# A change to a kernel

A Trainium2 kernel in raw Bass. Each change is traced through the code before it is run; then its result is given, and at the end why.

## The inputs

From the reference program:

~~~python
kernel_name = 'mk_gnn_preln_d2_gnn_r8_2e2e8d'
~~~

The reference program's inputs, by name, type and shape:

~~~text
x: float32 [6250, 160]
src: int32 [200000]
dst: int32 [200000]
edge_attr_3: float32 [200000, 3]
edge_attr_4: float32 [200000, 4]
edge_attr_64: float32 [200000, 64]
node_vec1: float32 [6250, 1]
L0_gnn_W_skip0: float32 [64, 96]
L0_gnn_W_skip1: float32 [32, 32]
L0_gnn_W_nl0: float32 [64, 64]
L0_gnn_W_nl1: float32 [32, 32]
L0_gnn_W_fc1: float32 [64, 64]
L0_gnn_W_fc2: float32 [64, 224]
L0_gnn_W_out_s: float32 [96, 96]
L0_gnn_W_out_v: float32 [128, 32]
L1_gnn_lin1_ws: float32 [64, 64]
L1_gnn_lin1_wv: float32 [32, 32]
L1_gnn_fc_w1: float32 [64, 64]
L1_gnn_fc_w2: float32 [64, 224]
L1_gnn_sc_ws: float32 [64, 96]
L1_gnn_sc_wv: float32 [32, 32]
L1_gnn_lin2_ws: float32 [96, 96]
L1_gnn_lin2_wv: float32 [128, 32]
~~~

## The kernel

This version passes the check below. Parts that the changes do not touch are left out, as marked.

~~~python
import numpy as np
import concourse.bass as bass
from concourse import mybir
from contextlib import ExitStack
FP32 = mybir.dt.float32
INT32 = mybir.dt.int32
ALU = mybir.AluOpType
ACT = mybir.ActivationFunctionType
AX = mybir.AxisListType
P = 125
NODES = 6250
EDGES = 200000
S_CH, V_CH = 64, 32
CH = S_CH + 3 * V_CH
# ... lines 15 to 17 left out
G = 8
GROUPS = EDGES // (P * G)
HID = 64
WCOLS = 224
MSG = 96 + 3 * 128
# ... lines 23 to 28 stand in the diff
ACC_ROWS = NODES + 2 * P
LANES = 128
WINDOW = 128
ZERO_PARTS = 6
ZERO_COLS = ACC_ROWS // P * OUT // ZERO_PARTS
MAPS = CH + OUT
# ... lines 35 to 37 left out
def bc(ap, axis, n):
    ap = ap.unsqueeze(axis)
    shape = list(ap.shape)
    shape[axis] = n
    return ap.to_broadcast(shape)
def due(n, least=1):
    return not isinstance(n, int) or n >= least
def loop(engine, first, end, body, peel=1):
    for i in range(first, first + peel):
        body(i)
    with engine.Fori(first + peel, end) as i:
        body(i)
def exists(i):
    return not isinstance(i, int) or i >= 0
class Phase:
    pass
def allocate(nc, ctx):
    k = Phase()
    def sb(name, shape, dt=FP32):
        return ctx.enter_context(nc.sbuf_tensor(name, shape, dt))
# ... lines 58 to 64 stand in the diff
    k.iota_row = sb("iota_row", [128, WINDOW])
    k.base = sb("base", [128, GROUPS])
    k.base_i = sb("base_i", [128, GROUPS], INT32)
    k.near_i = sb("near_i", [128, GROUPS, 2], INT32)
    k.near_rows = sb("near_rows", [128, GROUPS])
    k.moved = sb("moved", [128, GROUPS])
    k.narrow = sb("narrow", [128, 1], INT32)
# ... lines 72 to 79 left out
    k.banks = [ctx.enter_context(nc.psum_tensor(f"bank{n}", [128, BANK], FP32)) for n in range(8)]
    k.table = [nc.dram_tensor(f"table{l}", [NODES, CH], FP32).ap() for l in (0, 1)]
    k.x1 = nc.dram_tensor("x1", [P, NT * CH], FP32).ap()
    k.spans = nc.dram_tensor("spans", [GROUPS // 2, 8], FP32).ap()
    k.rhat = nc.dram_tensor("rhat", [P, GROUPS * G * 3], FP32).ap()
    k.acc = [[nc.dram_tensor(f"acc{l}_{n}", [ACC_ROWS, OUT], FP32).ap() for n in range(ACCS)]
# ... lines 86 to 90 left out
def zero_past_nodes(engine, k, layer):
    rows = k.acc[layer][0][NODES:ACC_ROWS, :].rearrange("(p t) c -> p (t c)", p=P)
    engine.dma_start(rows, k.zero[:, 0:2 * OUT]).then_inc(k.zeroed[layer], 16)
ZEROINGS = (ACCS - 1) * ZERO_PARTS + 1
def setup_phase(nc, k, w, ea3, attr, dst_col):
    ctx = ExitStack()
    with ctx:
        def sb(name, shape, dt=FP32):
            return ctx.enter_context(nc.sbuf_tensor(name, shape, dt))
        def sem(name):
            return ctx.enter_context(nc.semaphore(name))
# ... lines 102 to 108 left out
        PART = GROUPS // 2
        dst = sb("dst", [P, GROUPS, G], INT32)
        ends_p = sb("ends_p", [P, 8, PART])
        ends = sb("ends", [PART, 8])
        ends_row = sb("ends_row", [128, PART, 8])
# ... lines 114 to 119 left out
        iota_m = sb("iota_m", [128, 1])
        step = sb("step", [128, GROUPS])
        least_step = sb("least_step", [128, 1])
        fits = sb("fits", [128, 1])
# ... lines 124 to 136 stand in the diff
        def _(sp):
# ... lines 138 to 146 stand in the diff
                for to, of in (
                    (a[0:64, 0:64], w[l]["lin_s"]), (a[0:64, 128:224], w[l]["skip_s"]),
                    (a[64:96, 64:96], w[l]["lin_v"]), (a[96:128, 96:128], w[l]["lin_v"]),
# ... lines 150 to 159 left out
                ):
                    sp.dma_start(to, of).then_inc(s_weights, 16)
                    n += 1
                for half in (0, 64):
                    for to, of, size in ((W_SS, 0, 64), (W_SV, 64, 64), (W_VV, 128, 32),
                                         (W_DOT, 160, 32), (W_CROSS, 192, 32)):
                        sp.dma_start(fc2[half:half + 64, to:to + size],
                                     w[l]["fc2"][:, of:of + size]).then_inc(s_weights, 16)
                        n += 1
            sp.wait_ge(s_ends, 8)
            sp.dma_start(k.spans, ends[:, :]).then_inc(s_spans, 16)
# ... lines 171 to 196 stand in the diff
            for c in range(CHUNKS):
                act.wait_ge(s_sum, c + 1)
                if c:
# ... lines 200 to 202 left out
        def _(pe):
            pe.wait_ge(s_mask, 5)
            pe.wait_ge(s_ends_p, 8)
            for c in range(8):
                nc.tensor.transpose(k.banks[c][0:PART, 0:P], ends_p[:, c, :], k.ident[0:P, 0:P]).then_inc(s_ends_ps, 1)
        @block.vector
        def _(dve):
            nc.vector.memset(k.zero[:, :], 0.0)
            dve.wait_ge(s_dst, 16)
            halves_of = dst[:, :, :].rearrange("p g (h j) -> p (g h) j", h=2)
            for c in range(8):
                lo = PART * (c % 4)
                nc.vector.tensor_reduce(ends_p[:, c, :], halves_of[:, lo:lo + PART, :], AX.X,
                                        ALU.min if c < 4 else ALU.max).then_inc(s_ends_p, 1)
            for l in (0, 1):
                for weights in (k.maps_a[l], k.maps_b[l], k.fc1[l], k.map_q[l], k.map_yz[l]):
                    last = nc.vector.memset(weights[:, :], 0.0)
            last.then_inc(s_cleared, 1)
            steps = 0
            for c in range(CHUNKS):
                v = ea[:, c, :].rearrange("p (e i) -> p e i", i=3)
                dve.wait_ge(s_ea[c], 16)
                nc.vector.tensor_tensor(sq[:, :], ea[:, c, :], ea[:, c, :], ALU.mult).then_inc(s_step, 1)
                dve.wait_ge(s_step, 2 * c + 1)
                nc.vector.tensor_reduce(ss[:, :], sq[:, :].rearrange("p (e i) -> p e i", i=3), AX.X,
                                        ALU.add).then_inc(s_sum, 1)
                dve.wait_ge(s_norm, c + 1)
                nc.vector.reciprocal(inv[:, :], nrm[:, :]).then_inc(s_step, 1)
                dve.wait_ge(s_step, 2 * c + 2)
# ... lines 232 to 244 stand in the diff
            def parts(x):
                return x.rearrange("p (e g) -> p e g", e=4)
            def near_parts(x):
                return x.rearrange("p (e g h) -> p e g h", e=4, h=2)
            nc.vector.tensor_scalar(iota_m[0:NEAR, :], iota_p[0:NEAR, :], 0.0, None, ALU.add)
            nc.vector.tensor_scalar(iota_m[NEAR:128, :], iota_p[NEAR:128, :], -float(NEAR), None,
                                    ALU.add).then_inc(s_last, 1)
            nc.vector.tensor_tensor(parts(k.base[:, :]), least[:, :, :, 0], least[:, :, :, 1], ALU.min)
# ... lines 253 to 257 left out
            dve.wait_ge(s_last, 2)
            for h in (0, 1):
                rows = slice(NEAR * h, NEAR * (h + 1))
                last = nc.vector.tensor_scalar(parts(k.near_rows[rows, :]), least[rows, :, :, h],
                                               float(NODES - NEAR), iota_m[rows, 0:1], ALU.min, ALU.add)
            last.then_inc(s_last, 1)
            dve.wait_ge(s_last, 3)
            nc.vector.tensor_tensor(span[:, :], greatest_of[:, :], k.base[:, :], ALU.subtract)
            nc.vector.tensor_reduce(near_widest[:, :], near_span[:, :], AX.X, ALU.max).then_inc(s_last, 1)
            dve.wait_ge(s_last, 4)
# ... lines 268 to 271 left out
            nc.vector.tensor_reduce(widest[:, :], span[:, :], AX.X, ALU.max).then_inc(s_last, 1)
            dve.wait_ge(s_last, 5)
            nc.vector.tensor_scalar(k.moved[:, :], step[:, :], -1.0, iota_p[:, 0:1], ALU.mult, ALU.add)
            nc.vector.tensor_reduce(least_step[:, :], step[:, :], AX.X, ALU.min)
            nc.vector.scalar_tensor_tensor(fits[:, :], widest[:, :], float(WINDOW), near_fits[:, :], ALU.is_lt,
                                           ALU.mult).then_inc(s_last, 1)
            dve.wait_ge(s_last, 6)
            nc.vector.scalar_tensor_tensor(k.narrow[:, :], least_step[:, :], 0.0, fits[:, :], ALU.is_ge, ALU.mult)
            dve.wait_ge(s_weights, 16 * n_weights)
# ... lines 281 to 300 left out
def node_phase(nc, k, phase, x_in, x_out):
    combine, project = phase > 0, phase < 2
    ctx = ExitStack()
    with ctx:
        def sb(name, shape, dt=FP32):
            return ctx.enter_context(nc.sbuf_tensor(f"nodes{phase}_{name}", shape, dt))
        def sem(name):
            return ctx.enter_context(nc.semaphore(f"n{phase}_{name}"))
# ... lines 309 to 328 left out
        if project:
            std_ready, table_stored, skip_stored = sem("std_ready"), sem("table_stored"), sem("skip_stored")
            transposed, hT_ready, mapped, maps_ready = (
                sem("transposed"), sem("hT_ready"), sem("mapped"), sem("maps_ready"))
        last = phase - 1
# ... lines 334 to 352 left out
        def _(sp):
            def program(copies):
                def load(n, b):
                    sp.dma_start(x[b][:, :, :].rearrange("p t c -> p (t c)"),
                                 x_in[:, bass.ds(n * (NB * CH), NB * CH)]).then_inc(in_dma[b], 16)
                    for a in range(copies):
                        sums = k.acc[last][a][0:NODES, :].rearrange("(p t) c -> p (t c)", p=P)
# ... lines 360 to 375 left out
        def _(dve):
            def program(copies):
                def both(i):
                    for b in (0, 1):
# ... lines 380 to 382 left out
                        if combine:
# ... lines 384 to 400 left out
                            for c in range(3):
                                lo = S_CH + V_CH * c
                                ins = nc.vector.tensor_tensor(
# ... lines 404 to 438 left out
        def _(act):
# ... lines 440 to 448 left out
            def maps_out(n):
# ... lines 450 to 453 left out
                for t in range(NB):
# ... lines 455 to 458 left out
                    if phase == 1:
                        by_node = k.attr_c[:, bass.ds(n * NB + t, 1)]
                        nc.scalar.activation(maps[:, t, 0:128], bank[0:P, 0:128], ACT.Copy, scale=by_node)
                        nc.scalar.activation(maps[:, t, 128:CH], bank[0:P, MAPS_A:MAPS_A + V_CH], ACT.Copy,
                                             scale=by_node)
# ... lines 464 to 502 left out
        if project:
            @block.tensor
            def _(pe):
                def step(n):
# ... lines 507 to 509 left out
                    for t in range(NB):
# ... lines 511 to 513 left out
                        ins = nc.tensor.transpose(k.banks[bank][0:V_CH, col:col + P], h[:, t, 128:CH],
                                                  k.ident[0:P, 0:P])
                    ins.then_inc(transposed, 1)
# ... lines 517 to 519 left out
                    for t in range(NB):
                        bank = k.banks[3 + t]
                        nc.tensor.matmul(bank[0:P, 0:MAPS_A], hT_a[:, t, :], maps_a[:, :], start=True, stop=True)
                        nc.tensor.matmul(bank[0:P, MAPS_A:MAPS], hT_b[:, t, :], maps_b[:, :], start=True,
                                         stop=True).then_inc(mapped, 1)
                loop(pe, 0, STEPS, step)
def edge_phase(nc, k, layer, ef, idx, idx_rows, keycol, keys, vec, e0=None):
    ctx = ExitStack()
    with ctx:
        def sb(name, shape, dt=FP32):
            return ctx.enter_context(nc.sbuf_tensor(f"e{layer}_{name}", shape, dt))
        def two(name, shape, dt=FP32):
            return [sb(f"{name}{b}", shape, dt) for b in (0, 1)]
        def sem(name):
            return ctx.enter_context(nc.semaphore(f"e{layer}_{name}"))
        def sems(name, n=2):
            return [sem(f"{name}{m}") for m in range(n)]
        ef_in = two("ef", [128, 4 * P])
        idx_in = two("idx", [LANES, G], INT32)
        key_in = two("key", [P, G], INT32)
        keyrow = two("keyrow", [P, G, P], INT32)
        vec_in = two("vec", [P, G, 3])
        hid = two("hid", [128, 4 * P])
        wts = two("wts", [P, G, WCOLS])
        xg = two("xg", [LANES, G, CH])
        msg = two("msg", [P, G, MSG])
        same_in = two("same", [P, G, WINDOW])
        slot = two("slot", [LANES, G], INT32)
        outs = two("outs", [LANES, G, OUT])
        if layer == 1:
            e0_all = sb("e0_all", [P, GROUPS * G])
        qs = two("q", [P, G, S_CH])
        y = sb("y", [P, G, 3, V_CH])
# ... lines 553 to 563 stand in the diff
        by_e = sb("by_e", [P, G, 3, V_CH])
        if layer == 0:
            hot = two("hot", [2 * NEAR, G // 2 * P])
            xw = two("xw", [2 * NEAR, CH])
            row_of = two("row_of", [2 * NEAR, G // 2 * P], INT32)
        fc1, fc2 = k.fc1[layer], k.fc2[layer]
        out_s, out_v = k.out_s[layer], k.out_v[layer]
        same = [x[:, :, :].rearrange("p g e -> p (g e)")[:, 0:G * P].rearrange("p (g e) -> p g e", e=P)
                for x in same_in]
        agg_sb = two("agg_sb", [128, MSG])
        winT = two("winT", [128, 4, WINDOW])
        win_outs = two("win_outs", [WINDOW, OUT])
        moved_in = two("moved_in", [WINDOW, WINDOW])
        relative = sb("relative", [P, G])
        hid_ps = k.banks[0]
        w_ps, turned_ps, mapped_ps, sums_ps, x_ps = k.banks[1:3], k.banks[3:5], k.banks[5], k.banks[6], k.banks[7]
        agg_ps = k.banks[3:5]
        win_T_ps, win_out_ps = k.banks[5], k.banks[6]
        indexed, features, loaded, gathered = sems("indexed"), sems("features"), sems("loaded"), sems("gathered")
        keyed = sems("keyed")
# ... lines 584 to 590 stand in the diff
        if layer == 0:
            hot_ready = sem("hot_ready")
            x_psum, x_ready = sem("x_psum"), sem("x_ready")
            rows_in, window_in = sems("rows_in"), sems("window_in")
        added = [sems(f"added{b}_", G) for b in (0, 1)]
        passed, went_on, lanes_set = sem("passed"), sem("went_on"), sem("lanes_set")
        win_added = [added[0][0], added[1][0]]
        win_agg = [added[0][1], added[1][1]]
        moved_ready = added[0][2]
        summed = [added[0][3], added[1][3]]
        q_ready, spread = slotted, finished
        if layer == 1:
            e0_in = sem("e0_in")
        level, side_level = sem("level"), sem("side_level")
        LAST = GROUPS // 2 - 1
# ... lines 606 to 614 left out
        def pair(i, b, q):
            return i * 8 + (4 * b + q)
        def rounds(i, b, r):
            return (i * 2 + b) * len(X_ROUNDS) + r
        def before(i, b):
            return (i, 0) if b else (i - 1, 1)
        @block.sync
        def _(sp):
            def program(x_window, windowed):
                def load_early(i, b):
                    g = i * 2 + b
                    if not x_window:
                        if due(i):
                            sp.wait_ge(gathered[b], i * (16 * G))
                        sp.dma_start(idx_in[b][0:P, :], idx[:, bass.ds(g * G, G)]).then_inc(indexed[b], 16)
                    if due(i):
                        sp.wait_ge(hid_psum[b], i)
                    sp.dma_start(ef_in[b][:, :], ef[bass.ds(g * 128, 128), :]).then_inc(features[b], 16)
                def load_vectors(i, b):
                    g = i * 2 + b
                    if windowed:
                        if due(i):
                            sp.wait_ge(messages[b], i)
                        sp.dma_start(key_in[b][:, :], keycol[:, bass.ds(g * G, G)]).then_inc(keyed[b], 16)
                        if due(i):
                            sp.wait_ge(spread, i * 2 + (b - 1))
# ... lines 641 to 647 stand in the diff
                    g, b = i * 2 + (b - 1), 1 - b
# ... lines 649 to 655 stand in the diff
                    if due(i):
                        sp.wait_ge(hot_ready, i * 2 + (b - 1))
                    for h in (0, 1):
                        lo = h * (G // 2 * P)
# ... lines 660 to 662 left out
                def load_window(i, b):
                    if due(i):
                        sp.wait_ge(x_psum, (i * 2 + (b - 1)) * len(X_ROUNDS))
                        sp.sem_inc(went_on, 1)
                    for h in (0, 1):
                        first = sp.value_load(k.near_i[0:1, bass.ds(i * 2 + b, 1), h:h + 1]
                                              .rearrange("p g h -> p (g h)"), min_val=0, max_val=NODES - NEAR)
                        sp.dma_start(xw[b][h * NEAR:(h + 1) * NEAR, :],
                                     k.table[layer][bass.ds(first, NEAR), :]).then_inc(window_in[b], 16)
                def store_window(i, b):
                    sp.wait_ge(sums_ready, i * 2 + (b + 1))
# ... lines 674 to 679 left out
                    first = sp.value_load(k.base_i[0:1, bass.ds(i * 2 + b, 1)], min_val=0, max_val=NODES - 1)
# ... lines 681 to 712 left out
                if windowed:
# ... lines 714 to 716 left out
                    for b in (0, 1):
                        sp.wait_ge(win_added[b], (LAST + 1) * 16)
# ... lines 719 to 722 left out
        def _(pool):
            def program(x_window, windowed):
# ... lines 725 to 728 left out
                def before_gathers(i, b):
                    pool.wait_ge(indexed[b], (i + 1) * 16)
                    if due(i):
                        pool.wait_ge(messages[b], i)
                    pool.sem_inc(passed, 1)
                def scatter(i, b, j):
                    if isinstance(i, int) and i + b + j == 0:
# ... lines 736 to 743 stand in the diff
                        pool.wait_ge(added[0][j + G - ACCS], (i + 1) * 16)
                    else:
                        if due(i):
                            pool.wait_ge(added[1][j + G - ACCS], i * 16)
                    pool.sem_inc(passed, 1)
                    pool.indirect_dma_start(k.acc[layer][j % ACCS],
                                            bass.IndirectOffsetOnAxis(ap=slot[b][:, j:j + 1], axis=0),
                                            outs[b][:, j, :], None, compute_op=ALU.add).then_inc(added[b][j], 16)
# ... lines 752 to 776 left out
                for b in (0, 1):
                    for j in range(G):
                        pool.wait_ge(added[b][j], (LAST + 1) * 16)
            choose(pool, program)
        @block.tensor
        def _(pe):
            def program(x_window, windowed):
# ... lines 784 to 799 left out
                def weights(i, b, q):
# ... lines 801 to 826 left out
                def turn(i, b, q):
                    if q == 0:
                        pe.wait_ge(messages[b], i + 1)
                    if due(i) or b or q:
                        pe.wait_ge(turned_ready, pair(i, b, q) * 2)
                    for j in (0, 1):
                        for c, (lo, size) in enumerate(((0, 96), (96, 128), (224, 128))):
                            ins = nc.tensor.transpose(turned_ps[j][0:size, c * P:(c + 1) * P],
                                                      msg[b][:, 2 * q + j, lo:lo + size], k.ident[0:P, 0:P])
                        ins.then_inc(turned_psum, 1)
                def map_pair(i, b, q):
                    pe.wait_ge(turned_ready, pair(i, b, q) * 2 + 2)
                    if due(i) or b or q:
                        pe.wait_ge(mapped_ready, pair(i, b, q))
                    for j in (0, 1):
# ... lines 842 to 845 left out
                        ins = nc.tensor.matmul(to[:, 160:224], turned[j][:, 2, :], k.map_yz[layer][:, :],
                                               start=True, stop=True)
                    ins.then_inc(mapped_psum, 1)
                def sum_pair(i, b, q):
                    if q == 0:
                        pe.wait_ge(finished, i * 2 + (b + 1))
# ... lines 852 to 859 stand in the diff
                    if j == 0:
                        pe.wait_ge(messages[b], i + 1)
                        pe.wait_ge(spread, i * 2 + (b + 1))
                        if due(i):
                            pe.wait_ge(win_agg[b], i)
                    ins = nc.tensor.matmul(agg_ps[b][:, 0:MSG], same_in[b][:, j, :], msg[b][:, j, :],
                                           start=j == 0, stop=j == G - 1)
                    if j == G - 1:
                        ins.then_inc(summed[b], 1)
                def transposes(i, b):
                    pe.wait_ge(win_agg[b], i + 1)
                    if due(i) or b:
                        pe.wait_ge(turned_ready, i * 2 + b)
                    for c in range(4):
                        lo = 0 if c == 0 else 96 + 128 * (c - 1)
                        ins = nc.tensor.transpose(win_T_ps[:, c * WINDOW:(c + 1) * WINDOW],
                                                  agg_sb[b][:, lo:lo + 128], k.ident[:, :])
                    ins.then_inc(turned_psum, 1)
                def map_window(i, b):
                    pe.wait_ge(turned_ready, i * 2 + (b + 1))
                    if due(i) or b:
                        pe.wait_ge(sums_ready, i * 2 + b)
# ... lines 882 to 888 left out
                    for c in range(3):
                        lo = 96 + V_CH * c
                        ins = nc.tensor.matmul(win_out_ps[:, lo:lo + V_CH], winT[b][:, 1 + c, :], out_v[:, :],
                                               start=False, stop=c == 2)
                    ins.then_inc(sums_psum, 1)
                def windows(i, b, next_weights):
                    last = before(i, b)
# ... lines 896 to 903 left out
                def pairs(i, b, next_hidden, next_weights):
                    one = before(i, b)
                    two = before(*one)
                    for q in range(4):
                        last = (i, b, q - 1) if q else (*one, 3)
# ... lines 909 to 926 left out
                def slot(i, b, ahead_too=True):
# ... lines 928 to 953 left out
        def _(act):
            def program(x_window, windowed):
                def hidden(i, b):
# ... lines 957 to 959 left out
                    else:
                        nc.scalar.activation(hid[b][:, :], hid_ps[:, 0:4 * P], ACT.Silu,
                                             scale=HID ** -0.5).then_inc(hid_ready[b], 1)
                def weights(i, b, q):
# ... lines 964 to 967 left out
                    first = 2 * q if x_window else G // 2 * (q % 2) + 2 * (q // 2)
                    to = wts[b][:, first:first + 2, :]
                    of = w_ps[q % 2][0:P, 0:2 * WCOLS].rearrange("p (j w) -> p j w", j=2)
                    if layer == 1:
                        for j in (0, 1):
                            nc.scalar.activation(to[:, j, 0:W_SV], of[:, j, 0:W_SV], ACT.Copy,
                                                 scale=e0_all[:, bass.ds((i * 2 + b) * G + (first + j), 1)])
                        to, of = to[:, :, W_SV:WCOLS], of[:, :, W_SV:WCOLS]
                    nc.scalar.activation(to, of, ACT.Copy).then_inc(w_ready[q % 2], 1)
                def spread_q(i, b, tiles):
                    if 0 in tiles:
                        act.wait_ge(q_ready, i * 2 + (b + 1))
                    for j in tiles:
                        for c in range(3):
                            lo = 96 + 128 * c
                            ins = nc.scalar.activation(msg[b][:, j, lo:lo + S_CH], qs[b][:, j, :], ACT.Copy,
                                                       scale=vec_in[b][:, j, c:c + 1])
                    if G - 1 in tiles:
                        ins.then_inc(spread, 1)
                def x_out(i, b, r):
                    tiles = X_ROUNDS[r]
                    act.wait_ge(x_psum, rounds(i, b, r) + 1)
                    nc.scalar.activation(xg[b][0:P, tiles[0]:tiles[-1] + 1, :].rearrange("p j c -> p (j c)"),
                                         x_ps[0:P, 0:len(tiles) * CH], ACT.Copy).then_inc(x_ready, 1)
                def turned_out(i, b, q):
                    if due(i) or b or q:
                        act.wait_ge(mapped_psum, pair(i, b, q))
                    for j in (0, 1):
                        act.wait_ge(turned_psum, pair(i, b, q) * 2 + (j + 1))
                        nc.scalar.activation(turned[j][0:96, 0, :], turned_ps[j][0:96, 0:P], ACT.Copy)
                        nc.scalar.activation(turned[j][:, 1:3, :].rearrange("c m e -> c (m e)"),
                                             turned_ps[j][:, P:3 * P], ACT.Copy).then_inc(turned_ready, 1)
                def mapped_out(i, b, q):
                    if due(i):
                        act.wait_ge(sums_psum, pair(i - 1, b, q) + 1)
                    act.wait_ge(mapped_psum, pair(i, b, q) + 1)
                    nc.scalar.activation(
                        mapped[b][:, 2 * q:2 * q + 2, 0:224],
                        mapped_ps[0:P, :].rearrange("p (j c) -> p j c", j=2)[:, :, 0:224],
                        ACT.Copy).then_inc(mapped_ready, 1)
                def sums_out(i, b, q):
                    if due(i):
                        act.wait_ge(added[b][2 * q], i * 16)
# ... lines 1011 to 1018 stand in the diff
                        nc.scalar.activation(agg_sb[b][:, :], agg_ps[b][:, 0:MSG], ACT.Copy).then_inc(win_agg[b], 1)
                    def transposed_out():
                        act.wait_ge(turned_psum, i * 2 + (b + 1))
                        nc.scalar.activation(winT[b][:, :, :].rearrange("c m e -> c (m e)"), win_T_ps[:, :],
                                             ACT.Copy).then_inc(turned_ready, 1)
                    def rows_out():
                        act.wait_ge(sums_psum, i * 2 + (b + 1))
                        if due(i):
                            act.wait_ge(win_added[b], i * 16)
                        nc.scalar.activation(win_outs[b][:, :], win_out_ps[:, 0:OUT],
                                             ACT.Copy).then_inc(sums_ready, 1)
                    return window_out, transposed_out, rows_out
                def windows(i, b, next_weights, next_spread=True):
                    last = before(i, b)
# ... lines 1033 to 1040 left out
                def pairs(i, b, next_hidden, next_weights):
                    one = before(i, b)
                    two = before(*one)
                    for q in range(4):
                        last = (i, b, q - 1) if q else (*one, 3)
# ... lines 1046 to 1070 left out
                def slot(i, b, ahead_too=True):
# ... lines 1072 to 1097 left out
        def _(dve):
            def program(x_window, windowed):
                tt = nc.vector.tensor_tensor
# ... lines 1101 to 1107 left out
                def moved_of(i, b):
                    if due(i):
                        dve.wait_ge(sums_psum, i * 2 + (b - 1))
                    nc.vector.tensor_scalar(moved_in[b][:, :], k.iota_row[:, :],
                                            k.moved[:, bass.ds(i * 2 + b, 1)], None,
                                            ALU.is_equal).then_inc(moved_ready, 1)
                def products(i, b, last):
                    n = i * 2 + b
                    def reached(l):
                        dve.wait_ge(level, n * 3 + l)
# ... lines 1118 to 1130 left out
                    if windowed:
# ... lines 1132 to 1136 left out
                        tt(qs[b][:, :, :], W[:, :, W_SV:W_DOT], X[:, :, 0:S_CH], ALU.mult).then_inc(q_ready, 1)
# ... lines 1138 to 1144 left out
                    tt(MV[:, :, :, 0:32], V, bc(W[:, :, W_VV:W_SV], 2, 3), ALU.mult).then_inc(level, 1)
                    if x_window and not last:
                        hot_of(i + 1, b)
                    reached(1)
                    tt(cross[:, :, 2:5:2, :], bc(y[:, :, 0, :], 2, 2), bc(e[:, :, 1:3], 3, V_CH), ALU.mult)
                    tt(cross[:, :, 1:4:2, :], bc(y[:, :, 2, :], 2, 2), bc(e[:, :, 0:2], 3, V_CH), ALU.mult)
                    tt(cross[:, :, 0, :], y[:, :, 1, :], bc(e[:, :, 2], 2, V_CH), ALU.mult)
                    tt(cross[:, :, 5, :], y[:, :, 1, :], bc(e[:, :, 0], 2, V_CH), ALU.mult)
                    ins = tt(dd[:, :, :], d[:, :, 0, :], d[:, :, 1, :], ALU.add)
                    ins.then_inc(level, 1)
                    if windowed:
                        tt(same_in[b][:, :, :], bc(k.iota_row[0:P, :], 1, G), bc(relative[:, :], 2, WINDOW),
                           ALU.is_equal)
                    reached(2)
                    tt(dd[:, :, :], dd[:, :, :], d[:, :, 2, :], ALU.add).then_inc(level, 1)
                    tt(MV[:, :, :, 32:64], cross[:, :, 0:3, :], cross[:, :, 3:6, :], ALU.subtract)
# ... lines 1161 to 1199 stand in the diff
                        if windowed:
                            if exists(before(i, b)[0]):
                                moved_of(*before(i, b))
                            continue
# ... lines 1204 to 1216 stand in the diff
                if x_window:
                    hot_of(0, 0)
                    hot_of(0, 1)
                loop(dve, 0, LAST, both, peel=2)
                both(LAST, last=True)
                if windowed:
# ... lines 1223 to 1230 stand in the diff
        "lin_v": "L0_gnn_W_nl1", "fc1": "L0_gnn_W_fc1", "fc2": "L0_gnn_W_fc2",
        "out_s": "L0_gnn_W_out_s", "out_v": "L0_gnn_W_out_v"},
    1: {"skip_s": "L1_gnn_sc_ws", "skip_v": "L1_gnn_sc_wv", "lin_s": "L1_gnn_lin1_ws",
# ... lines 1234 to 1236 left out
def build(nc, t, out):
    ctx = ExitStack()
    with ctx:
        k = allocate(nc, ctx)
        w = {l: {name: t[full] for name, full in _WEIGHTS[l].items()} for l in (0, 1)}
        setup_phase(nc, k, w, t["ea3"], t["attr"], t["dst_col"])
# ... lines 1243 to 1280 left out
~~~

## The check

Each version is built for the chip and then run in the instruction-level simulator with its race detector on. The run must end, and the outputs must be finite and agree with the reference within bounds. A version can fail by a data race, a semaphore race, a deadlock, NaN or inf, wrong values, a read of memory that it has not written, or a refusal by the build. The simulator fills memory that was never written with NaN and refuses most reads of bytes that still belong to an earlier tile. The race detector takes semaphore waits and drains, with what follows from them, as order. Queue order serves between TensorE's matmuls and transposes, except in the row-tile case below; on another engine it does not order a compute instruction's write after an earlier compute instruction's read, whatever the distance. It also counts as data races, when nothing orders them, two engines on one PSUM bank and 32-partition quadrant, reads included; two matmuls from different row tiles of one tiling mode into one bank and quadrant; and two Pool instructions in which different Q7 cores both read or both write the same 16 partitions, the cores being counted from each operand's start partition. A wait on an engine's compute instruction covers its earlier compute instructions. Most reads of SBUF or PSUM bytes last written under another tensor's name are refused, padding included.

## Change 1, to the kernel above

~~~diff
--- before.py
+++ after.py
@@ -23,6 +23,7 @@
 OUT = 96 + 3 * V_CH
 FEATS = 352
 ROW = 256
+SUMS = 2 * 97
 X_ROUNDS = ((4, 5), (6, 7), (0, 1), (2, 3))
 NEAR = 64
 ACCS = 4
@@ -58,7 +59,8 @@
     k.zero = sb("zero", [P, ZERO_COLS])
     k.zeroed = [ctx.enter_context(nc.semaphore(f"zeroed{l}")) for l in (0, 1)]
     k.ident = sb("ident", [128, 128])
-    k.earlier = sb("earlier", [P, P])
+    k.falling = sb("falling", [P, 1])
+    k.limit = sb("limit", [P, 1])
     k.trash_i = sb("trash_i", [LANES, 1], INT32)
     k.trash = sb("trash", [LANES, 1])
     k.attr_c = sb("attr_c", [P, NT])
@@ -124,13 +126,13 @@
         iota_ri = sb("iota_ri", [128, WINDOW], INT32)
         iota_pi = sb("iota_pi", [128, 1], INT32)
         iota_p = sb("iota_p", [128, 1])
-        s_cleared, s_weights, s_attr = sem("cleared"), sem("weights"), sem("attr")
+        s_cleared, s_weights = sem("cleared"), sem("weights")
         s_ea = [sem(f"ea_in{c}") for c in range(CHUNKS)]
         s_sum, s_norm, s_step, s_unit, s_stored = (
             sem("sum_sq"), sem("norm"), sem("dve_step"), sem("unit"), sem("rhat_stored"))
         s_filled, s_mask = sem("filled"), sem("masks")
-        s_dst, s_ends_p, s_ends_ps, s_ends, s_spans, s_row, s_last = (
-            sem("dst_in"), sem("ends_p"), sem("ends_psum"), sem("ends"), sem("spans_out"), sem("ends_row"),
+        s_dst, s_ends_p, s_ends_ps, s_ends, s_spans, s_last = (
+            sem("dst_in"), sem("ends_p"), sem("ends_psum"), sem("ends"), sem("spans"),
             sem("last"))
         block = ctx.enter_context(nc.Block())
         @block.sync
@@ -138,9 +140,9 @@
             sp.dma_start(dst[:, :, :].rearrange("p g j -> p (g j)"), dst_col).then_inc(s_dst, 16)
             for c in range(CHUNKS):
                 sp.dma_start(ea[:, c, :], ea3[:, c * EC * 3:(c + 1) * EC * 3]).then_inc(s_ea[c], 16)
-            sp.dma_start(k.attr_c[:, :], attr).then_inc(s_attr, 16)
+            sp.dma_start(k.attr_c[:, :], attr).then_inc(s_weights, 16)
             sp.wait_ge(s_cleared, 1)
-            n = 0
+            n = 1
             for l in (0, 1):
                 a, b, fc1, fc2 = k.maps_a[l], k.maps_b[l], k.fc1[l], k.fc2[l]
                 t0 = 128 + 96
@@ -171,26 +173,24 @@
             sp.wait_ge(s_spans, 16)
             sp.dma_start(ends_row[:, :, :].rearrange("p g e -> p (g e)"),
                          k.spans.rearrange("(o g) e -> o (g e)", o=1).to_broadcast([128, 4 * GROUPS])
-                         ).then_inc(s_row, 16)
+                         ).then_inc(s_spans, 16)
             for c in range(CHUNKS):
                 sp.wait_ge(s_unit, c + 1)
                 sp.dma_start(k.rhat[:, c * EC * 3:(c + 1) * EC * 3], ea[:, c, :]).then_inc(s_stored, 16)
             sp.wait_ge(s_stored, 16 * CHUNKS)
             sp.wait_ge(s_weights, 16 * n)
-            sp.wait_ge(s_attr, 16)
-        n_weights = 2 * (16 + 10)
+        n_weights = 1 + 2 * (16 + 10)
         @block.gpsimd
         def _(pool):
             pool.iota(k.trash_i[:, :], pattern=[[0, 1]], base=NODES, channel_multiplier=1).then_inc(s_mask, 1)
             pool.iota(iota_ri[:, :], pattern=[[1, WINDOW]], base=0, channel_multiplier=0).then_inc(s_mask, 1)
             pool.iota(iota_pi[:, :], pattern=[[0, 1]], base=0, channel_multiplier=1).then_inc(s_mask, 1)
             pool.memset(k.ident[:, :], 0.0).then_inc(s_filled, 1)
-            pool.memset(k.earlier[:, :], 1.0).then_inc(s_filled, 1)
-            pool.wait_ge(s_filled, 2)
+            pool.iota(k.falling[:, :].bitcast(INT32), pattern=[[0, 1]], base=(127 + 62) << 23,
+                      channel_multiplier=-(1 << 23)).then_inc(s_mask, 1)
+            pool.wait_ge(s_filled, 1)
             pool.affine_select(out=k.ident[:, :], in_=k.ident[:, :], compare_op=ALU.not_equal, fill=1.0,
                                base=0, pattern=[[-1, 128]], channel_multiplier=1).then_inc(s_mask, 1)
-            pool.affine_select(out=k.earlier[:, :], in_=k.earlier[:, :], compare_op=ALU.is_gt, fill=0.0,
-                               base=0, pattern=[[-1, P]], channel_multiplier=1).then_inc(s_mask, 1)
             pool.wait_ge(s_mask, 5)
         @block.scalar
         def _(act):
@@ -232,13 +232,14 @@
                 nc.vector.tensor_tensor(v, v, bc(inv[:, :], 2, 3), ALU.mult).then_inc(s_unit, 1)
             dve.wait_ge(s_mask, 5)
             nc.vector.tensor_copy(k.trash[:, :], k.trash_i[:, :])
+            nc.vector.tensor_scalar(k.limit[:, :], k.falling[:, :], 2.5, None, ALU.mult)
             nc.vector.tensor_copy(k.iota_row[:, :], iota_ri[:, :])
             nc.vector.tensor_copy(iota_p[:, :], iota_pi[:, :]).then_inc(s_last, 1)
             for c in range(8):
                 dve.wait_ge(s_ends_ps, c + 1)
                 nc.vector.tensor_reduce(ends[:, c:c + 1], k.banks[c][0:PART, 0:P], AX.X,
                                         ALU.min if c < 4 else ALU.max).then_inc(s_ends, 1)
-            dve.wait_ge(s_row, 16)
+            dve.wait_ge(s_spans, 32)
             dve.wait_ge(s_last, 1)
             by_half = ends_row[:, :, :].rearrange("p (g h) e -> p e g h", h=2)
             least, greatest = by_half[:, 0:4, :, :], by_half[:, 4:8, :, :]
@@ -553,11 +554,9 @@
         d = sb("d", [P, G, 3, V_CH])
         dd = sb("dd", [P, G, V_CH])
         cross = sb("cross", [P, G, 6, V_CH])
-        masked = sb("masked", [P, G, P])
-        count = sb("count", [P, G])
-        away = sb("away", [P, G])
-        move = sb("move", [P, G])
-        target = sb("target", [P, G], INT32)
+        mass = two("mass", [P, G])
+        away = two("away", [P, G])
+        move = two("move", [P, G])
         turned = two("turned", [128, 3, P])
         mapped = two("mapped", [P, G, ROW])
         kept = two("kept", [P, G, 3])
@@ -584,7 +583,7 @@
         hid_psum, hid_ready = sems("hid_psum"), sems("hid_ready")
         messages = sems("messages")
         w_psum, w_ready = sems("w_psum"), sems("w_ready")
-        slotted, finished = sem("slotted"), sem("finished")
+        slotted, finished, keys_used = sem("slotted"), sem("finished"), sem("keys_used")
         turned_psum, turned_ready = sem("turned_psum"), sem("turned_ready")
         mapped_psum, mapped_ready = sem("mapped_psum"), sem("mapped_ready")
         sums_psum, sums_ready = sem("sums_psum"), sem("sums_ready")
@@ -641,7 +640,7 @@
                     else:
                         first = isinstance(i, int) and (i, b) == (1, 0)
                         if due(i):
-                            sp.wait_ge(slotted, 1 if first else i * 2 + (b - 2))
+                            sp.wait_ge(keys_used, 1 if first else i * 2 + (b - 2))
                     sp.dma_start(vec_in[b][:, :, :].rearrange("p g a -> p (g a)"),
                                  vec[:, bass.ds(g * (G * 3), G * 3)]).then_inc(loaded[b], 16)
                 def load_keys(i, b):
@@ -649,7 +648,7 @@
                     col = keycol[:, bass.ds(g * G, G)]
                     row = keys[bass.ds(g, 1), :].to_broadcast([P, G * P])
                     if due(g, 2):
-                        sp.wait_ge(slotted, g - 1)
+                        sp.wait_ge(keys_used, g - 1)
                     sp.dma_start(keyrow[b][:, :, :].rearrange("p g e -> p (g e)"), row).then_inc(keyed[b], 16)
                     sp.dma_start(key_in[b][:, :], col).then_inc(keyed[b], 16)
                 def load_rows(i, b):
@@ -736,8 +735,8 @@
                         if layer == 0:
                             pool.wait_ge(k.zeroed[0], 16 * ZEROINGS)
                         pool.wait_ge(lanes_set, 1)
-                    if j % 2 == 0:
-                        pool.wait_ge(sums_ready, pair(i, b, j // 2) + 1)
+                    if j == 0:
+                        pool.wait_ge(slotted, i * 2 + (b + 1))
                     if j >= ACCS:
                         pool.wait_ge(added[b][j - ACCS], (i + 1) * 16)
                     elif b:
@@ -852,8 +851,8 @@
                     if due(i) or b or q:
                         pe.wait_ge(sums_ready, pair(i, b, q))
                     for j in (0, 1):
-                        row = mapped[b][:, 2 * q + j, :].rearrange("p (h c) -> p h c", h=2)[:, :, 0:96]
-                        ins = nc.tensor.matmul(sums_ps[0:P, j * OUT:(j + 1) * OUT], same[b][:, 2 * q + j, :],
+                        row = mapped[b][:, 2 * q + j, :].rearrange("p (h c) -> p h c", h=2)[:, :, 0:97]
+                        ins = nc.tensor.matmul(sums_ps[0:P, j * SUMS:(j + 1) * SUMS], same[b][:, 2 * q + j, :],
                                                row, start=True, stop=True)
                     ins.then_inc(sums_psum, 1)
                 def agg_window(i, b, j):
@@ -1011,8 +1010,10 @@
                     if due(i):
                         act.wait_ge(added[b][2 * q + 1], i * 16)
                     act.wait_ge(sums_psum, pair(i, b, q) + 1)
-                    nc.scalar.activation(outs[b][0:P, 2 * q:2 * q + 2, :].rearrange("p j c -> p (j c)"),
-                                         sums_ps[0:P, 0:2 * OUT], ACT.Copy).then_inc(sums_ready, 1)
+                    sums = sums_ps[0:P, 0:2 * SUMS].rearrange("p (j h c) -> p j h c", j=2, h=2)
+                    nc.scalar.activation(mass[b][:, 2 * q:2 * q + 2], sums[:, :, 1, 96], ACT.Copy)
+                    nc.scalar.activation(outs[b][0:P, 2 * q:2 * q + 2, :].rearrange("p j (h c) -> p j h c", h=2),
+                                         sums[:, :, :, 0:96], ACT.Copy).then_inc(sums_ready, 1)
                 def window_steps(i, b):
                     def window_out():
                         act.wait_ge(summed[b], i + 1)
@@ -1161,39 +1162,30 @@
                     reached(3)
                     tt(M[:, :, 64:96], dd[:, :, :], W[:, :, W_DOT:W_CROSS], ALU.mult).then_inc(messages[b], 1)
                 def finish(i, b):
-                    for j in range(G):
-                        if due(i):
-                            dve.wait_ge(added[b][j], i * 16)
-                    dve.wait_ge(slotted, i * 2 + (b + 1))
-                    nc.vector.tensor_copy(slot[b][0:P, :], target[:, :])
                     dve.wait_ge(mapped_ready, pair(i, b, 4))
                     part = mapped[b][:, :, 96:128]
                     vectors = mapped[b][:, :, 128:224].rearrange("p g (c m) -> p g c m", c=3)
                     tt(by_e[:, :, :, :], bc(part, 2, 3), bc(kept[b][:, :, :], 3, V_CH),
                        ALU.mult).then_inc(side_level, 1)
-                    dve.wait_ge(side_level, (i * 2 + b) * 4 + 4)
+                    dve.wait_ge(side_level, max(1, 2 * (i * 2 + b)) if isinstance(i, int) else i * 4 + 2 * b)
                     tt(vectors, vectors, by_e[:, :, :, :], ALU.add).then_inc(finished, 1)
-                def rows_to_add(i, b):
-                    n = i * 2 + b
-                    def reached(l):
-                        dve.wait_ge(side_level, n * 4 + l)
-                    S, keys_c = same[b], key_in[b][:, :]
+                def same_keys(i, b):
+                    keys_c = key_in[b][:, :]
                     dve.wait_ge(keyed[b], (i + 1) * 32)
                     if due(i):
                         dve.wait_ge(sums_psum, pair(i - 1, b, 4))
-                    tt(S[:, :, :], keyrow[b][:, :, :], bc(keys_c, 2, P), ALU.is_equal).then_inc(side_level, 1)
-                    reached(1)
-                    for j in range(G):
-                        nc.vector.tensor_tensor_reduce(
-                            out=masked[:, j, :], in0=S[:, j, :], in1=k.earlier[:, :], scale=1.0,
-                            scalar=0.0, op0=ALU.mult, op1=ALU.add, accum_out=count[:, j:j + 1])
-                    nc.vector.tensor_scalar(away[:, :], keys_c, -1.0, k.trash[0:P, 0:1],
-                                            ALU.mult, ALU.add).then_inc(side_level, 1)
-                    reached(2)
-                    nc.vector.scalar_tensor_tensor(move[:, :], count[:, :], 1.0, away[:, :],
-                                                   ALU.min, ALU.mult).then_inc(side_level, 1)
-                    reached(3)
-                    tt(target[:, :], move[:, :], keys_c, ALU.add).then_inc(slotted, 1)
+                    tt(same[b][:, :, :], keyrow[b][:, :, :], bc(keys_c, 2, P), ALU.is_equal)
+                    nc.vector.tensor_scalar(away[b][:, :], keys_c, -1.0, k.trash[0:P, 0:1],
+                                            ALU.mult, ALU.add).then_inc(keys_used, 1)
+                def slots(i, b):
+                    dve.wait_ge(sums_ready, pair(i, b, 4))
+                    dve.wait_ge(keys_used, i * 2 + (b + 1))
+                    nc.vector.scalar_tensor_tensor(move[b][:, :], mass[b][:, :], k.limit[:, 0:1], away[b][:, :],
+                                                   ALU.is_lt, ALU.mult).then_inc(side_level, 1)
+                    last = isinstance(i, int) and (i, b) == (LAST, 1)
+                    dve.wait_ge(side_level, i * 4 + (2 * b + (2 if last else 3)))
+                    nc.vector.tensor_scalar(slot[b][0:P, :], move[b][:, :], -1.0, k.trash[0:P, 0:1],
+                                            ALU.mult, ALU.add).then_inc(slotted, 1)
                 def both(i, last=False):
                     for b in (0, 1):
                         products(i, b, last)
@@ -1204,13 +1196,18 @@
                         if exists(i - 1):
                             finish(i - 1, b)
                         nc.vector.tensor_copy(kept[b][:, :, :], vec_in[b][:, :, :])
-                        if exists(before(i, b)[0]):
-                            rows_to_add(*before(i, b))
+                        one = before(i, b)
+                        three = before(*before(*one))
+                        if exists(three[0]):
+                            slots(*three)
+                        if exists(one[0]):
+                            same_keys(*one)
                 for b in (0, 1):
                     if not x_window:
                         nc.vector.memset(idx_in[b][:, :], 0)
                     if not windowed:
                         nc.vector.memset(outs[b][:, :, :], 0.0)
+                        nc.vector.tensor_copy(mapped[b][:, :, 224:225], bc(k.falling[:, :], 1, G))
                         nc.vector.tensor_copy(slot[b][:, :], k.trash[:, :].to_broadcast([LANES, G]))
                 ins = nc.vector.memset(win_outs[1][:, :], 0.0)
                 ins.then_inc(lanes_set, 1)
@@ -1223,8 +1220,11 @@
                     moved_of(LAST, 1)
                 else:
                     finish(LAST, 0)
-                    rows_to_add(LAST, 1)
+                    slots(LAST - 1, 1)
+                    same_keys(LAST, 1)
                     finish(LAST, 1)
+                    slots(LAST, 0)
+                    slots(LAST, 1)
             choose(dve, program)
 _WEIGHTS = {
     0: {"skip_s": "L0_gnn_W_skip0", "skip_v": "L0_gnn_W_skip1", "lin_s": "L0_gnn_W_nl0",
~~~

### Trace

1. The hunks in order.
- Constants: adds `SUMS = 194`.
- allocate: `k.earlier` goes; `k.falling` and `k.limit`, both [125,1], come.
- Setup semaphores: `s_attr` folds into `s_weights`, `s_row` into `s_spans`; `n` starts at 1, `n_weights` is 53.
- Pool setup: an iota writes `k.falling` as INT32; `s_filled` is waited at 1.
- DVE setup: writes `k.limit`; waits `s_spans` at 32.
- Edge buffers: `masked`, `count` and `target` go; `mass`, `away` and `move` are pairs; `keys_used` is new.
- SP: vector and key loads wait on `keys_used`.
- Pool scatter: waits `slotted` once, at j == 0.
- PE: moving rows are 2×97, output 194 columns in bank 6.
- ACT: copies `mass`, then `outs`.
- DVE: `rows_to_add` becomes `same_keys` and `slots`; `finish` loses its slot copy; `mapped` column 224 is filled; the tail is reordered.

2. Setup counts. The attr DMA adds 16, and each layer has 16 + 10 DMAs, so both waits ask for 16·53, the full total. The spans DMA brings `s_spans` to 16, SP waits for 16 before issuing the second, and DVE waits for 32. No partial count can meet either wait. `s_mask` gets three iotas, the falling iota and one affine_select: five, matching `wait_ge(s_mask, 5)`. The ident memset alone gives `s_filled` 1.

3. Is `falling` legal and finite? Base is 189<<23 = 1585446912, below 2^31. Partition 124 has exponent field 65, so the values are normal, 2^(62-p). All are multiples of 2^23 with small factors, exact even in fp32 arithmetic. The Trainium skill does not say how wide the iota multiplier field is; no printed line refuses it. `limit` is 2.5·2^(62-p), written after the mask wait and read in later blocks.

4. Does mass identify the first row of a key? Column 224 holds 2^(62-e), so mass[p] is the sum over equal keys. With no earlier equal row it is at most 2·2^(62-p), rounding included. With one it is at least 3·2^(62-p). The threshold 2.5 separates these. Then `move` is trash−key for a first row and 0 otherwise, and `slot = trash - move` is the key or trash. All are small exact integers. The old code kept the same row: count 0 gave move 0 and target equal to the key.

5. Shapes. A `mapped` row has 256 columns, split 2×128. `[0:97]` takes 0..96 and 128..224. Column 96 belongs to `part`, which is written; its sum is unused. `mapped_out` writes 0:224 and `finish` writes 128:224, so 224 survives. It is written under `mapped` by `tensor_copy(mapped[b][:, :, 224:225], ...)` in the non-windowed program. Two outputs use 388 of 512 fp32 columns in one bank, and each is start and stop, so the has_written clearing described by the Trainium skill's PSUM page costs nothing. The ACT views are [P,2] for mass and [P,2,2,96] for outs on both sides.

6. Bank 6 between PE and ACT: the increment of `sums_ready` sits on the second ACT copy, and a wait on it covers the mass copy. `sum_pair` waits `sums_ready` at pair(i,b,q), so the next matmul follows both reads.

7. `side_level` by hand, with trip n = 2i+b. finish(m) runs in trip m+2, slots(m) in trip m+3.
- finish(0): total 1, formula max(1,0) = 1. finish(1), trip 3: 2, formula 2.
- slots(0), trip 3, after finish(1): 3, formula 3.
- Middle, finish(m): m+1 finishes and m−1 slots, 2m. slots(m): m+2 finishes and m+1 slots, 2m+3. Both match.
- Tail with N = 2·LAST+1: finish(N−1) 2N−2; slots(N−2) 2N−1; finish(N) 2N; slots(N−1) 2N+1; slots(N) 2N+2. The last has its own constant 2, giving 2N+2.
Each wait equals the running total, so none hangs or passes early.

8. `keys_used`. same_keys(n−1) runs in trip n after the `kept` copy, so it reaches n there. load_vectors(i,b) overwrites what trip n = 2i+b−2 read, and waits for exactly that value, or 1 for (1,0). load_keys(g) waits g−1, covering same_keys(g−2). Its increment is on the second reader, which covers the first.

9. Is a WAR on DVE's own buffers left open? `away[b]`: slots(n) reads it in trip n+3, then waits on that read's `side_level`, and same_keys(n+2) writes afterwards. `move[b]`: slots(n) waits `keys_used` n+1, whose instruction follows slots(n−2) in trip n+1, and the same holds in the tail. `by_e`: finish(m) follows either the `side_level` wait of slots or the `level` waits of products, later than the previous add. `kept`: `finish` waits on its first operation before the copy. These all close.

10. `slot` across engines. `finish` lost its eight `added` waits. `slots(i,b)` waits `sums_ready` at pair(i,b,4), and every `sums_out` waits added[b][2q] and [2q+1] at i·16, so all eight scatters of the previous use are done. The same chain protects `mass`: a scatter follows `slotted`, which follows the read. On i = 0 the DVE initial copies precede instructions already awaited. Rows 125..127 keep trash, under `lanes_set`.

11. `same` for PE: `sum_pair` waits `finished` at n+1. same_keys(n) is in trip n+1, finish(n) in trip n+2; in the tail same_keys(N) stands before finish(N). The removed slotted wait in `finish` leaves no hole.

12. Scatter: with one wait at j == 0, are later outs ready? `slotted` n+1 implies pair(i,b,4), all four copies. That closes, since later j follow on Pool.

13. Can the later `slotted` deadlock? slots(n−3) in trip n waits ACT's sums of n−3. Those need finish(n−3), from trip n−1, and scatters of n−5, whose slots ran in trip n−2. The old code waited `sums_psum` for n−3 at the same place. On Pool, scatter(m) now needs DVE trip m+3, after products(m+3), hence the gathers of m+3 where Pool gathers. Formerly it needed trip m+2. The order of gathers and scatters lies in lines left out (752 to 776), so this stays open, and no printed line shows a cycle.

14. Weighing. Counts, arithmetic, shapes and hazards all close on printed lines. The riskiest new access is the write of `slot[b]` without `added` waits, closed by `dve.wait_ge(sums_ready, pair(i, b, 4))` through ACT's `added` waits. The residual risk is a Pool-queue deadlock from the scatter waiting one trip later, then a builder limit on the iota multiplier. The forecast is a pass.

Verdict before the run: it passes the check (chance of passing: 70 in 100).

### Result

The version passed the check. It also gave the right result on a Trainium2 chip.

## Why change 1 passed

A near version failed with a data race:

~~~text
RaceCondition: Single-core race (core 0)
WRITE(e0_move) without proper synchronization with prior op READ(e0_move) which is DVE instruction #4377, but this WRITE is only synchronized with DVE instructions through #4376.
Prior Instruction I-6339 : DVE TensorScalarPtr wait:S[e0_kept_move]>=199 out=[dt.int32@e0_slot0_set:[[8, 125], [1, 8]]] in=[dt.float32@e0_move_set:[[8, 125], [1, 8]], -1, dt.float32@trash_set:[[1, 125], [1, 1]]] op0=AluOpType.mult reverse0=False op1=AluOpType.add reverse1=False apply_transpose=False is_tensor_scalar_addr=False is_scalar_tensor_tensor=False is_tensor_tensor_scan=False negate_second_output=False  update:S[e0_slotted]++1
[cut]
~~~

From that version to this one (the hunks that bear on the fault; 7 others are left out):

~~~diff
--- before.py
+++ after.py
@@ -558,5 +557,5 @@
         mass = two("mass", [P, G])
         away = two("away", [P, G])
-        move = sb("move", [P, G])
+        move = two("move", [P, G])
         turned = two("turned", [128, 3, P])
         mapped = two("mapped", [P, G, ROW])
@@ -1182,8 +1181,9 @@
                     dve.wait_ge(sums_ready, pair(i, b, 4))
                     dve.wait_ge(keys_used, i * 2 + (b + 1))
-                    nc.vector.scalar_tensor_tensor(move[:, :], mass[b][:, :], k.limit[:, 0:1], away[b][:, :],
-                                                   ALU.is_lt, ALU.mult).then_inc(kept_move, 1)
-                    dve.wait_ge(kept_move, i * 2 + (b + 1))
-                    nc.vector.tensor_scalar(slot[b][0:P, :], move[:, :], -1.0, k.trash[0:P, 0:1],
+                    nc.vector.scalar_tensor_tensor(move[b][:, :], mass[b][:, :], k.limit[:, 0:1], away[b][:, :],
+                                                   ALU.is_lt, ALU.mult).then_inc(side_level, 1)
+                    last = isinstance(i, int) and (i, b) == (LAST, 1)
+                    dve.wait_ge(side_level, i * 4 + (2 * b + (2 if last else 3)))
+                    nc.vector.tensor_scalar(slot[b][0:P, :], move[b][:, :], -1.0, k.trash[0:P, 0:1],
                                             ALU.mult, ALU.add).then_inc(slotted, 1)
                 def both(i, last=False):
~~~

The risk lies in `slots`, where the Vector engine writes `move` that its own earlier instruction reads. By the stated check, queue order does not put a write after an earlier read on that engine, so a wait must cover the read.

`GROUPS` is 200 and `LAST` is 99. In the near version, which has one `move`, the message's reader has `wait:S[e0_kept_move]>=199` and writes `e0_slot0_set`: `i * 2 + (b + 1)` is 199 at (99, 0), so it is the tail's `slots(LAST, 0)`. The cut message does not print the writer. It is likely the `scalar_tensor_tensor` of `slots(LAST, 1)`, issued next. Its waits, on `sums_ready` and `keys_used` 200, follow neither the read nor anything after it. The `kept_move` wait covers only the write before the read, which fits "only synchronized with DVE instructions through #4376".

Here `move = two("move", [P, G])`, so (99, 1) writes `move[1]`, last read by `slots(LAST - 1, 1)`. `same_keys(LAST, 1)` comes after that read and raises `keys_used` to 200, and `dve.wait_ge(keys_used, i * 2 + (b + 1))` waits for it. In the loop, slots(n-2) likewise precedes same_keys(n) in trip n+1.

The rule comes from the check and the message. The near version on a chip: not run.

The trace in hindsight. Step 9 decided it: `keys_used` n+1 "follows slots(n−2) in trip n+1", and the tail keeps that order. Recounted: `n_weights` 53; base 189·2^23 = 1585446912; 388 PSUM columns; last `side_level` 4·99 + 4 = 400, equal to 200 finishes plus 200 slots.

Step 14 names the `slot[b]` write as the riskiest access, while the near version broke on `move`, which step 9 had closed.

Step 13 left the Pool order open because it rests on left-out lines; the pass shows no deadlock on the arms that ran. Step 3's doubt about the iota multiplier is settled by the build and the chip's right result.

To carry over. When a scratch tile is written and read on one Vector queue, find for each rewrite a wait that covers the previous read, and check the unrolled tail separately, where two calls stand back to back without the loop body's waits between them.
